# A change to a kernel

A Trainium2 kernel in raw Bass. Each change is traced through the code before it is run; then its result is given, and at the end why.

## The inputs

From the reference program:

~~~python
kernel_name = 'mk_conv_seq_d4_conv_nchw512_r4_ee6c19'
~~~

The reference program's inputs, by name, type and shape:

~~~text
x: float32 [16, 128, 32, 32]
L0_conv_qkv_w: float32 [384, 128]
L0_conv_qkv_b: float32 [384]
L0_conv_proj_w: float32 [128, 128]
L0_conv_proj_b: float32 [128]
L1_conv_s_B: float32 [4, 128, 32, 32]
L2_conv_pre_g: float32 [128]
L2_conv_pre_b: float32 [128]
L2_conv_norm_g: float32 [128]
L2_conv_norm_b: float32 [128]
L2_conv_post_g: float32 [128]
L2_conv_post_b: float32 [128]
L2_conv_pos_emb: float32 [1, 128, 32, 32]
L2_conv_wq: float32 [128, 128]
L2_conv_wk: float32 [128, 128]
L2_conv_wv: float32 [128, 128]
L2_conv_wq0: float32 [64, 128]
L2_conv_wq1: float32 [64, 128]
L2_conv_wk0: float32 [64, 128]
L2_conv_wk1: float32 [64, 128]
L2_conv_wv0: float32 [64, 128]
L2_conv_wv1: float32 [64, 128]
L2_conv_sa_w1: float32 [16, 128, 1, 1]
L2_conv_sa_b1: float32 [16]
L2_conv_sa_w2: float32 [16, 16, 3, 3]
L2_conv_sa_b2: float32 [16]
L2_conv_sa_w3: float32 [1, 16, 1, 1]
L2_conv_sa_b3: float32 [1]
L2_conv_ff_w1: float32 [128, 256]
L2_conv_ff_b1: float32 [128]
L2_conv_ff_w2: float32 [128, 128]
L2_conv_ff_b2: float32 [128]
L2_conv_out_w: float32 [128, 128]
L2_conv_out_b: float32 [128]
L3_conv_Wq: float32 [16, 128]
L3_conv_bq: float32 [16]
L3_conv_Wk: float32 [16, 128]
L3_conv_bk: float32 [16]
L3_conv_Wv: float32 [128, 128]
L3_conv_bv: float32 [128]
L3_conv_gamma: float32 [1]
~~~

## The kernel

This version passes the check below. Parts that the changes do not touch are left out, as marked.

~~~python
from contextlib import ExitStack
import numpy as np
import concourse.bass as bass
from concourse import mybir
F32 = mybir.dt.float32
ACT, ALU, AX = mybir.ActivationFunctionType, mybir.AluOpType, mybir.AxisListType
P = 128
NB = 16
SIDE = 32
N = SIDE * SIDE
KC = N // P
HEADS, HD = 8, P // 8
# ... lines 13 to 17 left out
    def __init__(self, k, p):
        self.k, self.p = k, p
# ... lines 20 to 28 left out
    def index(self):
        return (self.k * 2 + self.p) % NB
F16 = mybir.dt.float16
PRODUCTS = [(0, 0), (0, 1), (1, 0)]
REACH = 2.0 ** 15.9
STEP = 2.0 ** 15
LEAST = 1e-30
class Heads:
    def __init__(self, kind, n, first):
        self.kind, self.n, self.first = kind, n, first
        self.width = 32 if kind == "S" else 64
        self.twos = n // 2
SLOTS = 16
LEAD = 3
PLACES = {
    False: dict(score=0.12, values=0.13, evac=0.50, score2=0.60, maxima=(0.62, 0.99), lead=(3.0, 3.0), lowest=0.86, turn=1.48,
                load=-19.4, reach=-15.96, bound=-4.74, qk=(-3.04, -2.27, -0.19, 2.66), v=(1.75, 2.73), proj=(15.99, 17.54)),
    True: dict(score=0.01, values=0.12, evac=0.13, score2=0.14, rate=(1.79, 1.95, 1.41), lead=(5.35, 4.59, 7.74), lowest=0.17, turn=0.72,
               load=-26.48, reach=-44.42, bound=-21.92, qk=(-20.62, -17.56, 1.31, 1.34), v=(5.02, 12.31), dqk=(0.36, 4.41, 5.28, 9.56),
               dsum=11.93, proj=(25.58, 31.69), first=((-11.0, -3.0), (-3.0, 5.0), (5.0, 12.5), (12.5, 19.5), (19.5, 25.5)))}
def in_halves(mixed, b, g):
# ... lines 50 to 55 stand in the diff
        self.x, self.xc = [sb(f"style_x{i}", [P, N]) for i in range(STYLES)], [sb(f"style_xc{p}", [P, N]) for p in range(2)]
        self.xt, self.total = [sb(f"style_xt{p}", [P, 2, 512]) for p in range(2)], sb("style_total", [P, STYLES])
        self.raw, self.apart, self.apart_t = sb("style_raw", [P, STYLES]), sb("style_apart", [P, P]), sb("style_apart_t", [P, P])
        self.loaded = [sem(f"style_loaded{i}") for i in range(STYLES)]
        self.summed, self.minus_ready, self.centred, self.turned_ready = sem("style_summed"), sem("style_minus"), sem("style_centred"), sem("style_turned")
        self.copied, self.gram_ready, self.added = sem("style_copied"), sem("style_gram"), sem("style_added")
        self.end_step, self.end_turned, self.end_gram = sem("style_end_step"), sem("style_end_turned"), sem("style_end_gram")
def timetable(groups):
    n_g = len(groups)
    size = SLOTS * n_g
    mixed = any(g.kind == "D" for g in groups)
    at = []
    add = lambda time, *step: at.append((time, len(at), step))
    place = PLACES[mixed]
    for b in range(NB):
        start = b * size
        ahead = start - size
        add(ahead + place["load"], "load", b)
        if b == 0 or not mixed:
            add(ahead + place["reach"], "reach", b)
            add(ahead + place["bound"], "bound", b)
# ... lines 77 to 83 stand in the diff
        for i in range(6):
            add(made + 4.80 + i, "stackload", b, i)
        for i in range(2):
            add(ahead + place["v"][i], "v", b, i)
# ... lines 88 to 143 left out
        for when, kind in ((-8.0, "next_load"), (2.5, "next_silu"), (2.6, "next_linear"), (3.0, "next_stats")):
            add(end + when, kind, NB - 1)
        for when, kind in ((0.1, "next_group"), (0.2, "next_factors"), (0.3, "next_z")):
# ... lines 147 to 153 left out
        for n, (kind, i) in enumerate(STYLE):
            add(end + 3.6 + 0.05 * n, kind, NB - 1, i)
    return [step for _, _, step in sorted(at)]
def numbered(steps, **uses):
    n, out = 0, {}
    for step in steps:
        if step[0] in uses:
# ... lines 161 to 167 stand in the diff
    d_g = next((g for g, x in enumerate(groups) if x.kind == "D"), None)
    s_heads = sum(g.n for g in groups if g.kind == "S")
# ... lines 170 to 175 stand in the diff
    for b, g, begin, end in turns:
        smax_n[b, g, begin, end] = max(smax_n.values(), default=0) + (64 if end - begin == KC else 64 * groups[g].twos)
    parts_of = lambda b, g: [step for step in turns if step[:2] == (b, g)]
    pv_n = numbered(steps, pv=1)
# ... lines 180 to 183 left out
    for b in range(NB):
        for g, group in enumerate(groups):
# ... lines 186 to 193 stand in the diff
        po = pairs[3][:, 1, :]
        flat = lambda t: t.rearrange("p a b -> p (a b)")
        xin, x_loaded = early or (nx.x, sem("x_loaded"))
        xe = nx.xe if mixed else xin
        qkf = nx.qkf if mixed else sb("qkf", [P, 2, N])
        parts = [sb(f"parts{w}", [P, 2, N], F16) for w in range(2)]
        stack = [[sb(f"stack{w}{p}", [P, s_heads // 2, N], F16) for p in range(2)] for w in range(2)]
        vs = [sb(f"vs{p}", [P, KC, s_heads, 32]) for p in range(2)]
# ... lines 202 to 204 left out
        late = nx.late if mixed else sb("late", [P, N])
        mx = [sb(f"mx{p}", [P, 2, 2, KC, 2]) for p in range(2)]
        negm = [sb(f"negm{p}", [P, P]) for p in range(2)]
# ... lines 208 to 210 left out
        wide = sb("wide", [P, N])
# ... lines 212 to 214 left out
        largest, nothing = sb("largest", [P, n_w]), sb("nothing", [P, n_w])
        xm, wr = sb("xm", [P, 2]), sb("wr", [P, n_w])
        reach, over = sb("reach", [P, n_w]), sb("over", [P, n_w])
        power, rescale = sb("power", [P, 2]), sb("rescale", [P, 2])
        parted, balance, turned = sb("parted", [P, 2]), sb("balance", [P, 2]), sb("turned", [P, 2])
# ... lines 220 to 225 left out
            dmax = sb("dmax", [P, N], F16)
            sel = sb("sel", [P, P], F16)
            esum = [sb(f"esum{half}", [P, N])[:, :] for half in range(2)]
            dsum = sb("dsum", [P, 512])
        const_ready, weighed = sem("const_ready"), sem("weighed")
        res_loaded = sem("res_loaded")
        xm_ready, wr_ready, ratio_step, balanced = sem("xm_ready"), sem("wr_ready"), sem("ratio_step"), sem("balanced")
        turn_step, factored, scaled = sem("turn_step"), sem("factored"), sem("scaled")
        st_full, st_free, mr_full, mr_free = sem("st_full"), sem("st_free"), sem("mr_full"), sem("mr_free")
        split_step, q_split, dsplit_step, d_split = sem("split_step"), sem("q_split"), sem("dsplit_step"), sem("d_split")
        parts_stored, stack_ready = sem("parts_stored"), sem("stack_ready")
# ... lines 237 to 252 left out
        half_of = lambda t, half: t[:, 512 * half:512 * half + 512]
# ... lines 254 to 376 left out
        def _(pool):
# ... lines 378 to 383 left out
            for step in steps:
# ... lines 385 to 397 left out
                            mm = nc.gpsimd.tensor_tensor(shift[b % 2][:, w:w + 1], bias["qk"][w], factor[b % 2][:, w, 0:1], ALU.mult)
# ... lines 399 to 428 left out
                if kind == "norm":
# ... lines 430 to 436 left out
                    nc.gpsimd.tensor_tensor(mine[:, :], mine[:, :], wide[:, :], ALU.mult).then_inc(norm_done, 1)
        @block.tensor
        def _(pe):
            first_pair = next(step for step in steps if step[0] == "pair")
# ... lines 441 to 447 stand in the diff
                    slot = slot_of(n)
                    if n > 2:
                        pe.wait_ge(mr_free, n - 2)
# ... lines 451 to 461 left out
                    nc.tensor.matmul(bank_of(n), W["qk"][w], half_of(xin, half), start=True, stop=True).then_inc(st_full, 1)
                if kind == "dqk":
                    w, half = step[2:]
                    nc.tensor.matmul(bank_of(n), W["dqk"][w], half_of(xe if w == 0 else xin, half), start=True, stop=True).then_inc(st_full, 1)
# ... lines 466 to 592 left out
                        mm = nc.tensor.matmul(slot[:, 0, :], W["proj"][i], half_of(osb[p][i], step[2]), start=(i == 0), stop=(i == n_out - 1))
                    mm.then_inc(mr_full, 1)
        @block.scalar
        def _(act):
            for step in steps:
# ... lines 598 to 659 left out
                if kind == "evac":
# ... lines 661 to 665 left out
                    elif b > 1:
                        act.wait_ge(mr_full, mr_n["proj", b - 2, 1])
                    act.wait_ge(pv_done, pv_n["pv", b, g, half, KC - 1])
# ... lines 669 to 690 stand in the diff
                        nc.vector.memset(stack[1][p][64 * h + 32:64 * h + 64, :, :], STEP).then_inc(const_ready, 1)
                for p in range(2):
                    nc.vector.memset(vs[p][:, :, 0:4, 16:32], 0.0)
                    nc.vector.memset(vs[p][:, :, 4:8, 0:16], 0.0)
# ... lines 695 to 878 left out
        for name, late in stages:
# ... lines 880 to 892 left out
def before(b, n=1):
    return not (isinstance(b.k, int) and 2 * b.k + b.p - n < 0)
def statistics(nc, tag, shared, x_in, images, mean, cov):
    with ExitStack() as ctx:
        sb = lambda name, shape: ctx.enter_context(nc.sbuf_tensor(f"{tag}_{name}", shape, F32))
        sem = lambda name: nc.alloc_semaphore(f"{tag}_{name}")
# ... lines 899 to 906 left out
        turned = [[pairs[p][:, h, :] for h in range(2)] for p in range(2)]
# ... lines 908 to 967 left out
                    nc.gpsimd.tensor_tensor(dst, minus[b.parity][:, :], shared["zero"], ALU.subtract).then_inc(end_copied, 1)
# ... lines 969 to 1012 left out
def root_factors():
    low, high, out = LEAST_ROOT, 1.0, []
    while high - low > CLOSE:
        top = max(((high * high + high * low + low * low) / 3.0) ** 0.5, TOP_SHARE * high)
        raw = [s * (3.0 * top * top - s * s) for s in (low, high, top)]
        b = 2.0 / (raw[2] + min(raw[:2]))
# ... lines 1019 to 1025 stand in the diff
        gain *= first / 2.0
    last = len(factors) - 1
    with ExitStack() as ctx:
        sb = lambda name, shape: ctx.enter_context(nc.sbuf_tensor(f"w_{name}", shape, F32))
        sem = lambda name: nc.alloc_semaphore(f"w_{name}")
# ... lines 1031 to 1035 left out
        ratio = sb("ratio", [P, 1])
        root = sb("root", [P, 1])
        power = sb("power", [P, 1])
        ridge = sb("ridge", [P, P])
        yz = sb("yz", [P, 2, 2, P])
# ... lines 1041 to 1046 stand in the diff
            sem("ratio_ready"), sem("root_ready"), sem("product"), sem("moved"), sem("offset_made"))
        block = ctx.enter_context(nc.Block())
        @block.vector
        def _(dve):
            nc.vector.memset(power[:, :], 0.5).then_inc(ratio_ready, 1)
# ... lines 1052 to 1080 left out
            nc.vector.tensor_scalar(move, p_end[:, 0:P], root[:, :], gain * gain, ALU.mult, ALU.mult).then_inc(moved, 1)
            dve.wait_ge(offset_made, 1)
# ... lines 1083 to 1088 stand in the diff
        def _(act):
# ... lines 1090 to 1094 left out
        def _(pe):
# ... lines 1096 to 1114 left out
    def __init__(self, sb, name, gain, shift):
        self.parts = [sb(f"{name}_parts{p}", [P, 12]) for p in range(2)]
        self.pair = [sb(f"{name}_pair{p}", [P, 2]) for p in range(2)]
        self.group = [sb(f"{name}_group{p}", [P, 2]) for p in range(2)]
        self.var = [sb(f"{name}_var{p}", [P, 1]) for p in range(2)]
        self.rstd = [sb(f"{name}_rstd{p}", [P, 1]) for p in range(2)]
        self.a = [sb(f"{name}_a{p}", [P, 1]) for p in range(2)]
        self.b = [sb(f"{name}_b{p}", [P, 1]) for p in range(2)]
        self.gain, self.shift = gain, shift
# ... lines 1124 to 1126 left out
    at = lambda n: b.times(GN_STEPS, n)
# ... lines 1128 to 1136 left out
    at = lambda n: b.times(GN_STEPS, n)
# ... lines 1138 to 1144 left out
    at = lambda n: b.times(GN_STEPS, n)
# ... lines 1146 to 1151 left out
GATE_STEPS = {
    "load": -3.00, "hstore": 0.20, "nstore": 2.90, "gstore": 3.15,
    "move": 0.89, "group1": 1.14, "conv1": 2.13, "group2": 2.54, "conv2": 3.08, "conv3": 3.64,
    "hidden": 0.77, "norm1": 1.65, "th1": 2.25, "u1": 2.51, "th2": 3.23, "norm2": 3.54, "th3": 3.55,
    "pow1": 0.28, "add": 1.24, "pow2": 2.23,
# ... lines 1157 to 1164 stand in the diff
        sem = lambda name: nc.alloc_semaphore(f"g_{name}")
# ... lines 1166 to 1172 stand in the diff
        gated, normed = ring("gated", 2, [P, N]), ring("normed", 2, [P, N])
        power, gain, rest, less = sb("power", [P, 1]), sb("gain", [P, 2]), sb("rest", [P, 4]), sb("less", [96, 1])
        parts, pair, minus = ring("parts", 2, [P, 12]), ring("pair", 2, [P, 2]), ring("minus", 2, [P, 2])
        var, rstd = ring("var", 2, [P, 1]), ring("rstd", 2, [P, 1])
        scale, shift = [ring(f"scale{n}", 2, [P, 1]) for n in range(2)], [ring(f"shift{n}", 2, [P, 1]) for n in range(2)]
        affine = [(V["c_pre_g"], V["c_pre_b"]), (V["c_norm_g"], V["c_norm_b"])]
        p_h, p_s1, p_s3, small = shared["bank_pairs"]
        p_s2, p_group = small[:, 0, 0:256], [small[:, 1, 2 * n:2 * n + 2] for n in range(2)]
        flat = lambda t: t.rearrange("p a b -> p (a b)")
        const_ready, edge_ready, pos_loaded, x0_loaded = sem("const_ready"), sem("edge_ready"), sem("pos_loaded"), [sem(f"x0_loaded{i}") for i in range(3)]
        h_made, hid_ready = sem("h_made"), sem("hid_ready")
# ... lines 1184 to 1186 left out
        field_ready, s2_made, th2_ready, u2_ready, s2_ready = sem("field_ready"), sem("s2_made"), sem("th2_ready"), sem("u2_ready"), sem("s2_ready")
# ... lines 1188 to 1193 stand in the diff
        def _(sp):
            sp.dma_start(x0[0][:, :], x_in[0]).then_inc(x0_loaded[0], 16)
            sp.dma_start(pos[:, :], pos_in).then_inc(pos_loaded, 16)
            for step, b in steps:
# ... lines 1198 to 1201 left out
                if step == "hstore":
                    sp.wait_ge(hid_ready, b + 1)
                    sp.dma_start(h_out[b], hid[b % 3][:, :]).then_inc(hid_stored[b % 3], 16)
                if step == "nstore":
                    sp.wait_ge(normed_ready, b + 1)
                    sp.dma_start(normed_out[b], normed[b % 2][:, :]).then_inc(normed_stored[b % 2], 16)
# ... lines 1208 to 1213 stand in the diff
                sp.wait_ge(gated_stored[i], 8 * NB)
                sp.wait_ge(normed_stored[i], 8 * NB)
        @block.gpsimd
        def _(pool):
            pool.wait_ge(const_ready, 1)
            pool.wait_ge(pos_loaded, 16)
            for step, b in steps:
                if step in ("pow1", "pow2"):
                    n = step == "pow2"
                    pool.wait_ge(norm_step[n], chain * b + 6)
                    nc.gpsimd.tensor_tensor(rstd[n][:, :], var[n][:, :], power[:, :], ALU.pow).then_inc(powed[n], 1)
# ... lines 1225 to 1230 stand in the diff
            for step, b in steps:
                if step == "move":
# ... lines 1233 to 1271 left out
                if step == "conv3":
# ... lines 1273 to 1275 left out
                    for first in range(2):
                        for side in range(2):
                            rows = slice(64 * side, 64 * side + 64)
# ... lines 1279 to 1284 stand in the diff
                if step == "hidden":
# ... lines 1286 to 1289 left out
                if step == "norm1":
# ... lines 1291 to 1293 left out
                    nc.scalar.activation(xs[b % 3][:, :], hid[b % 3][:, :], ACT.Identity, bias=shift[0][b % 2][:, :],
                                         scale=scale[0][b % 2][:, :]).then_inc(xs_scaled, 1)
# ... lines 1296 to 1310 left out
                if step == "th3":
                    act.wait_ge(s3_made, b + 1)
                    nc.scalar.activation(flat(p_s3), flat(p_s3), ACT.Tanh, bias=halves[2], scale=0.5).then_inc(th3_ready, 1)
                if step == "norm2":
                    act.wait_ge(norm_step[1], chain * b + 8)
                    if b > 1:
# ... lines 1317 to 1322 stand in the diff
            for i in range(2):
                nc.vector.memset(field[i][:, :, :], 0.0).then_inc(const_ready, 1)
            nc.vector.tensor_scalar(less[:, :], V["c_s1b"], -1.0, None, ALU.mult).then_inc(const_ready, 1)
            dve.wait_ge(const_ready, 4)
# ... lines 1327 to 1332 stand in the diff
                mm = nc.vector.tensor_reduce(rest[:, i:i + 1], add, AX.X, ALU.max, apply_absolute_value=True)
            mm.then_inc(most_step, 1)
            dve.wait_ge(pos_loaded, 16)
            nc.vector.tensor_reduce(rest[:, 2:3], pos[:, :], AX.X, ALU.max, apply_absolute_value=True).then_inc(most_step, 1)
            dve.wait_ge(most_step, 2)
            nc.vector.tensor_tensor(rest[:, 3:4], rest[:, 1:2], rest[:, 2:3], ALU.add).then_inc(most_step, 1)
            nc.vector.scalar_tensor_tensor(out=normed_most, in0=gain[:, 0:1], scalar=MOST_GN, in1=rest[:, 0:1], op0=ALU.mult, op1=ALU.add)
            dve.wait_ge(most_step, 3)
# ... lines 1341 to 1347 stand in the diff
                if step in ("stat1", "stat2"):
                    src = (hid, xs)[n][b % 3]
                    dve.wait_ge(*((xs_ready, b + 1) if n else (hid_ready, b + 1)))
                    nc.vector.bn_stats(parts[n][:, 0:6], src[:, 0:512]).then_inc(norm_step[n], 1)
# ... lines 1352 to 1394 left out
                if step == "gated":
                    dve.wait_ge(th3_ready, b + 1)
                    if b > 1:
# ... lines 1398 to 1403 stand in the diff
    SCORE, VALUES, PIECE, MAXIMA = 0.05, 0.2, 0.5, 0.8
    for b in range(NB):
        start = 8 * b
        add(start - 34, "load", b)
        add(start - 31, "silu", b)
        for half in range(2):
# ... lines 1410 to 1431 left out
        for half in range(2):
# ... lines 1433 to 1443 left out
OPENED = {("load", 0), ("load", 1), ("silu", 0), ("w23", 0, 0), ("w23", 0, 1), ("stats", 0), ("group", 0), ("factors", 0), ("z", 0)}
class Opening:
    def __init__(self, sb, sem, M, V, early_x, half_b1, w23, b23, ff_in, h_in):
        steps = closing_steps()
        self.st_n, self.mr_n = numbered(steps, w23=1, qk=1, score=2), numbered(steps, group=1, bound=1, v=1, pair=1, turn=1, dsum=1)
        self.x, self.xe, self.late = sb("next_x", [P, N])[:, :], sb("next_xe", [P, N])[:, :], sb("next_late", [P, N])[:, :]
        self.osb = [sb(f"next_osb{i}", [P, N])[:, :] for i in range(2)]
        self.qkf, self.dqf = sb("next_qkf", [P, 2, N])[:, :, :], sb("next_dqf", [P, 2, N])[:, :, :]
        self.ff, self.h = [self.x, early_x[:, :]], [self.xe, self.qkf[:, 0, :]]
        self.th, self.u, self.s = self.qkf[:, 1, :], self.dqf[:, 0, :], self.dqf[:, 1, :]
        self.fin, self.hb, self.z = self.osb[0], self.osb[1], self.late
        self.norm = GroupNorm(sb, "next_g", V["c_post_g"], V["c_post_b"])
        self.minus_half = sb("next_minus_half", [P, 1])
        self.mean4, self.half_b1, self.b1, self.w23, self.b23, self.ff_in, self.h_in = M["mean4"], half_b1, V["c_ff_b1"], w23, b23, ff_in, h_in
        self.ff_loaded, self.h_loaded = [sem(f"next_ff_loaded{p}") for p in range(2)], [sem(f"next_h_loaded{p}") for p in range(2)]
        self.st_full, self.st_free, self.mr_full, self.mr_free = sem("next_st_full"), sem("next_st_free"), sem("next_mr_full"), sem("next_mr_free")
        self.th_ready, self.u_ready, self.s_ready = sem("next_th_ready"), sem("next_u_ready"), sem("next_s_ready")
        self.gn_step, self.begun, self.rstd = sem("next_gn_step"), sem("next_begun"), sem("next_rstd")
        self.hb_ready, self.z_ready, self.weighed = sem("next_hb_ready"), sem("next_z_ready"), sem("next_weighed")
def closing(nc, M, V, shared, half_b1, w23, b23, ff_in, h_in, out, scratch, nx):
    zero, ident, ones = (shared[n] for n in ("zero", "ident", "ones"))
    steps = closing_steps()
# ... lines 1466 to 1470 left out
    with ExitStack() as ctx:
        sb = lambda name, shape, dt=F32: ctx.enter_context(nc.sbuf_tensor(f"d_{name}", shape, dt))
        sem = lambda name: nc.alloc_semaphore(f"d_{name}")
# ... lines 1474 to 1478 left out
        flat = lambda t: t.rearrange("p a b -> p (a b)")
        steps = [step for step in steps if step not in OPENED]
        ff, h = nx.ff, nx.h
# ... lines 1482 to 1485 left out
        largest, nothing, wr = sb("largest", [P, 2]), sb("nothing", [P, 2]), sb("wr", [P, 2])
        xm, over, reach = sb("xm", [P, 1]), sb("over", [P, 2]), sb("reach", [P, 2])
        parted, balance, turned = sb("parted", [P, 1]), sb("balance", [P, 1]), sb("turned", [P, 1])
        factor, shift = pair("factor", [64, 1]), pair("shift", [64, 1])
        qkf, parts = sb("qkf", [64, N]), sb("parts", [64, 2, N], F16)
        stack = [[sb(f"stack{w}{i}", [P, N], F16) for i in range(3)] for w in range(2)]
# ... lines 1492 to 1494 left out
        mx, negm = pair("mx", [P, KC, 2]), pair("negm", [P, P])
        top, low = sb("top", [KC, P], F16), sb("low", [KC, P], F16)
        dsum, sums_t, inverse = sb("dsum", [64, 512]), pair("sums", [P, KC]), pair("inverse", [P, KC])
        osb, wide, zb, y = pair("osb", [P, N]), sb("wide", [P, N]), pair("zb", [P, N]), pair("y", [P, N])
        gv = sb("gv", [P, 1])
        const_ready, weighed = sem("const_ready"), nx.weighed
        ff_loaded, h_loaded = nx.ff_loaded, nx.h_loaded
        st_full, st_free, mr_full, mr_free = nx.st_full, nx.st_free, nx.mr_full, nx.mr_free
        th_ready, u_ready, s_ready = nx.th_ready, nx.u_ready, nx.s_ready
        gn_step, begun, rstd, hb_ready, z_ready = nx.gn_step, nx.begun, nx.rstd, nx.hb_ready, nx.z_ready
        xm_ready, wr_ready, ratio_step, balanced = sem("xm_ready"), sem("wr_ready"), sem("ratio_step"), sem("balanced")
        turn_step, factored, scaled = sem("turn_step"), sem("factored"), sem("scaled")
        split_step, q_split, stack_ready = sem("split_step"), sem("q_split"), sem("stack_ready")
# ... lines 1508 to 1920 left out
def program(nc, x, style, pos, mats, vecs, at, vat, out, scratch):
    with ExitStack() as ctx:
        sb = lambda name, shape: ctx.enter_context(nc.sbuf_tensor(name, shape, F32))
        sem = lambda name: ctx.enter_context(nc.semaphore(name))
# ... lines 1925 to 1936 left out
        bank_pairs = [ctx.enter_context(nc.psum_tensor(f"banks{i}", [P, 2, 512], F32))[:, :, :] for i in range(4)]
# ... lines 1938 to 1968 left out
        with nc.cleanup_on_exit():
            attend(
                nc, "a", [Heads("S", 4, 0), Heads("S", 4, 4)], shared,
# ... lines 1972 to 1977 stand in the diff
            move = sb("move", [P, P])[:, :]
# ... lines 1979 to 1999 stand in the diff
    import concourse.bacc as _bacc
    from concourse.bass_utils import run_bass_kernel_spmd as _run
    i = {name: np.asarray(a) for name, a in inputs.items()}
# ... lines 2003 to 2013 left out
    between = lambda name, shape, dt: nc.dram_tensor(name, shape, dt, kind="Internal").ap()
# ... lines 2015 to 2020 left out
~~~

## The check

Each version is built for the chip and then run in the instruction-level simulator with its race detector on. The run must end, and the outputs must be finite and agree with the reference within bounds. A version can fail by a data race, a semaphore race, a deadlock, NaN or inf, wrong values, a read of memory that it has not written, or a refusal by the build. The simulator fills memory that was never written with NaN and refuses most reads of bytes that still belong to an earlier tile.

## Change 1, to the kernel above

~~~diff
--- before.py
+++ after.py
@@ -50,6 +50,28 @@
     return mixed and b == 0 and g < 2
 STYLE = [("style_shift", 0), ("style_shift", 1), ("style_turn", 0), ("style_shift", 2), ("style_turn", 1), ("style_gram", 0), ("style_shift", 3),
          ("style_turn", 2), ("style_gram", 1), ("style_turn", 3), ("style_gram", 2), ("style_gram", 3), ("style_apart", 0), ("style_end", 0)]
+FIRST = {("load", 0), ("load", 1), ("reach", 0), ("bound", 0), ("ratio", 0), ("scales", 0), ("split", 0), ("stackstore", 0), ("dsplit", 0),
+         *((kind, 0, w, half) for kind in ("qk", "dqk") for w in range(2) for half in range(2)),
+         *(("stackload", 0, i) for i in range(6)), *(("v", 0, i) for i in range(2))}
+class Front:
+    def __init__(self, sb, sem, W, scale_s, scale_d, x_in, xe_in, halves):
+        half = lambda name, *shape: sb(name, [P, *shape], F16)
+        self.tiles = {}
+        for name, tile in (
+                *((f"parts{w}", half(f"first_parts{w}", 2, N)) for w in range(2)),
+                *((f"dparts{w}0", half(f"first_dparts{w}", 2, N)) for w in range(2)),
+                *((f"stack{w}{p}", half(f"first_stack{w}{p}", 4, N)) for w, p in ((0, 0), (1, 0), (1, 1))),
+                *((f"vs{p}", sb(f"first_vs{p}", [P, KC, 8, 32], F32)) for p in range(2)), ("vd0", sb("first_vd0", [P, KC, P], F32)),
+                *((f"negm{p}", sb(f"first_negm{p}", [P, P], F32)) for p in range(2)), ("wide", sb("first_wide", [P, N], F32)),
+                ("dmax", half("first_dmax", N)), ("sel", half("first_sel", P)),
+                *((name, sb(f"first_{name}", [P, 4], F32)) for name in ("largest", "nothing", "wr", "reach", "over")),
+                *((name, sb(f"first_{name}", [P, 2], F32)) for name in ("power", "rescale", "parted", "balance", "turned", "shift0")),
+                ("factor0", sb("first_factor0", [P, 2, 2], F32))):
+            self.tiles[name] = tile
+        self.sems = {name: sem(f"first_{name}") for name in (
+            "x_loaded", "weighed", "wr_ready", "ratio_step", "balanced", "turn_step", "factored", "scaled", "st_full", "st_free", "mr_full", "mr_free",
+            "split_step", "q_split", "dsplit_step", "d_split", "parts_stored", "stack_ready")}
+        self.W, self.rescale, self.x_in, self.xe_in, self.halves = W, (scale_s, scale_d), x_in, xe_in, halves
 class Style:
     def __init__(self, sb, sem, x_in, mean, cov):
         self.x_in, self.mean, self.cov = x_in, mean, cov
@@ -77,7 +99,8 @@
             add(ahead + place["bound"] + 0.01, "ratio", b)
             add(ahead + place["bound"] + 0.80, "scales", b)
         for i in range(4):
-            add(ahead + place["qk"][i], "qk", b, i // 2, i % 2)
+            begin = max(place["qk"][i], (-8.0, -6.0)[i]) if mixed and b == 1 and i < 2 else place["qk"][i]
+            add(ahead + begin, "qk", b, i // 2, i % 2)
         made = ahead + place["qk"][3]
         add(made + 0.25, "split", b)
         add(made + 2.80, "stackstore", b)
@@ -161,7 +184,7 @@
             n += uses[step[0]]
             out[step] = n
     return out
-def attend(nc, tag, groups, shared, W, x_in, xe_in, res_in, out, scratch, scale_s, scale_d, bias, most, final, early=None, nx=None, styles=None):
+def attend(nc, tag, groups, shared, W, x_in, xe_in, res_in, out, scratch, scale_s, scale_d, bias, most, final, early=None, nx=None, styles=None, front=None):
     zero, ident, ones = (shared[n] for n in ("zero", "ident", "ones"))
     n_g = len(groups)
     mixed = any(g.kind == "D" for g in groups)
@@ -170,6 +193,8 @@
     steps = timetable(groups)
     st_n = numbered(steps, qk=1, dqk=1, score=2)
     mr_n = numbered(steps, bound=1, v=1, pair=1, turn=1, dsum=1, proj=1)
+    if front is not None:
+        steps = [step for step in steps if step not in FIRST]
     turns = [step[1:] for step in steps if step[0] == "turn"]
     turn_n = {step: n + 1 for n, step in enumerate(turns)}
     smax_n = {}
@@ -186,8 +211,9 @@
             wides += 64
             wide_n[b, g] = wides
     with ExitStack() as ctx:
-        sb = lambda name, shape, dt=F32: ctx.enter_context(nc.sbuf_tensor(f"{tag}_{name}", shape, dt))
-        sem = lambda name: nc.alloc_semaphore(f"{tag}_{name}")
+        tiles, sems = (front.tiles, front.sems) if front is not None else ({}, {})
+        sb = lambda name, shape, dt=F32: tiles[name] if name in tiles else ctx.enter_context(nc.sbuf_tensor(f"{tag}_{name}", shape, dt))
+        sem = lambda name: sems[name] if name in sems else nc.alloc_semaphore(f"{tag}_{name}")
         pairs = shared["bank_pairs"]
         mr = [pairs[0], pairs[1]]
         st = [pairs[2][:, 0, :], pairs[2][:, 1, :], pairs[3][:, 0, :]]
@@ -441,7 +467,7 @@
             for step in steps:
                 kind, b = step[:2]
                 p = b % 2
-                if step == first_pair:
+                if step == first_pair and front is None:
                     pe.wait_ge(const_ready, 7 + 3 * mixed)
                 if step in mr_n:
                     n = mr_n[step]
@@ -669,22 +695,23 @@
                     nc.scalar.activation(half_of(home(p, g), half), po, ACT.Copy).then_inc(evacuated, 1)
         @block.vector
         def _(dve):
-            nc.vector.memset(power[:, :], 0.5).then_inc(weighed, 1)
-            nc.vector.memset(rescale[:, 0:1], scale_s).then_inc(weighed, 1)
-            nc.vector.memset(rescale[:, 1:2], scale_d).then_inc(weighed, 1)
-            weights = W["qk"] + ([W["dqk"][1], W["dqk"][0]] if mixed else [])
-            for i, w in enumerate(weights):
-                mm = nc.vector.tensor_reduce(largest[:, i:i + 1], w, AX.X, ALU.max, apply_absolute_value=True)
-            mm.then_inc(weighed, 1)
-            if "qk" in bias:
-                for w in range(2):
-                    mm = nc.vector.tensor_reduce(nothing[:, w:w + 1], bias["qk"][w], AX.X, ALU.max, apply_absolute_value=True)
+            if front is None:
+                nc.vector.memset(power[:, :], 0.5).then_inc(weighed, 1)
+                nc.vector.memset(rescale[:, 0:1], scale_s).then_inc(weighed, 1)
+                nc.vector.memset(rescale[:, 1:2], scale_d).then_inc(weighed, 1)
+                weights = W["qk"] + ([W["dqk"][1], W["dqk"][0]] if mixed else [])
+                for i, w in enumerate(weights):
+                    mm = nc.vector.tensor_reduce(largest[:, i:i + 1], w, AX.X, ALU.max, apply_absolute_value=True)
                 mm.then_inc(weighed, 1)
-            else:
-                nc.vector.memset(nothing[:, :], LEAST).then_inc(weighed, 1)
-            dve.wait_ge(weighed, 5)
-            nc.vector.tensor_scalar(nothing[:, :], nothing[:, :], LEAST, None, ALU.add).then_inc(weighed, 1)
-            dve.wait_ge(weighed, 6)
+                if "qk" in bias:
+                    for w in range(2):
+                        mm = nc.vector.tensor_reduce(nothing[:, w:w + 1], bias["qk"][w], AX.X, ALU.max, apply_absolute_value=True)
+                    mm.then_inc(weighed, 1)
+                else:
+                    nc.vector.memset(nothing[:, :], LEAST).then_inc(weighed, 1)
+                dve.wait_ge(weighed, 5)
+                nc.vector.tensor_scalar(nothing[:, :], nothing[:, :], LEAST, None, ALU.add).then_inc(weighed, 1)
+                dve.wait_ge(weighed, 6)
             def constants():
                 for p in range(2):
                     for h in range(2):
@@ -1019,7 +1046,7 @@
         out.append((3.0 * top * top * b, b))
         low, high = b * min(raw[:2]), b * raw[2]
     return out
-def whiten(nc, M, shared, mean, cov, move, offset):
+def whiten(nc, M, shared, mean, cov, move, offset, front):
     factors, gain, take = root_factors(), 1.0, []
     for first, third in factors:
         take.append(-gain * gain * third / first)
@@ -1041,6 +1068,7 @@
         t = sb("t", [P, 2, P])
         p_trace, p_end = [shared["bank_pairs"][2][:, i, :] for i in range(2)]
         p_t, p_yz = [[shared["bank_pairs"][n][:, i, 0:2 * P] for i in range(2)] for n in range(2)]
+        zeroed = sem("zeroed")
         setup, diagonal_ready, trace_ready = sem("setup"), sem("diagonal_ready"), sem("trace_ready")
         zy_made, t_ready, yz_made, yz_ready = ([sem(f"{name}{s}") for s in range(2)] for name in ("zy_made", "t_ready", "yz_made", "yz_ready"))
         ratio_ready, root_ready, product, moved, offset_made = (
@@ -1083,6 +1111,26 @@
             nc.vector.tensor_tensor(offset, mean[1], p_trace[:, 0:1], ALU.subtract).then_inc(moved, 1)
         @block.gpsimd
         def _(pool):
+            tiles = front.tiles
+            for p in range(2):
+                nc.gpsimd.memset(tiles[f"negm{p}"][:, :], 0.0)
+                nc.gpsimd.memset(tiles[f"vs{p}"][:, :, 0:4, 16:32], 0.0)
+                nc.gpsimd.memset(tiles[f"vs{p}"][:, :, 4:8, 0:16], 0.0).then_inc(zeroed, 1)
+            nc.gpsimd.memset(tiles["wide"][:, :], 0.0)
+            nc.gpsimd.memset(tiles["dmax"][:, :], 0.0)
+            nc.gpsimd.memset(tiles["sel"][:, :], 0.0).then_inc(zeroed, 1)
+            pool.wait_ge(zeroed, 3)
+            for p in range(2):
+                nc.gpsimd.memset(tiles[f"vs{p}"][:, :, 0:4, 16:17], 1.0)
+                nc.gpsimd.memset(tiles[f"vs{p}"][:, :, 4:8, 0:1], 1.0).then_inc(zeroed, 1)
+            pool.wait_ge(zeroed, 5)
+            for h in range(2):
+                nc.gpsimd.memset(tiles["sel"][64 * h:64 * h + 2, :], STEP).then_inc(zeroed, 1)
+                pool.wait_ge(zeroed, 6 + h)
+            for p in range(2):
+                for h in range(2):
+                    nc.gpsimd.memset(tiles[f"stack1{p}"][64 * h + 32:64 * h + 64, :, :], STEP).then_inc(zeroed, 1)
+                    pool.wait_ge(zeroed, 8 + 2 * p + h)
             pool.wait_ge(ratio_ready, 2)
             nc.gpsimd.tensor_tensor(root[:, :], ratio[:, :], power[:, :], ALU.pow).then_inc(root_ready, 1)
         @block.scalar
@@ -1157,8 +1205,16 @@
     "stat1": 1.09, "aggr1": 1.12, "pair1": 1.20, "minus1": 1.45, "nvar1": 1.50, "var1": 1.52, "scale1": 1.62, "shift1": 1.63,
     "stat2": 2.20, "aggr2": 2.27, "pair2": 2.40, "minus2": 2.53, "nvar2": 2.56, "var2": 2.67, "field": 2.89, "scale2": 2.90,
     "shift2": 2.91, "u2": 3.28, "s2": 3.42, "gated": 4.03}
-def gate(nc, M, V, shared, halves, move, offset, x_in, pos_in, h_out, normed_out, gated_out, most):
-    steps = [(step, b) for _, b, step in sorted((when + b, b, step) for step, when in GATE_STEPS.items() for b in range(NB))]
+FRONT_ORDER = [(False, 0), (False, 1), (True, 0), (True, 1)]
+FIRST_STEPS = [
+    (-9.0, "first_load"), (-8.745, "first_ratio"), (-8.0, "first_reach"), (-7.9, "first_bound"), (-7.0, "first_scales"),
+    (0.95, "first_qk0"), (1.05, "first_qk1"), (1.25, "first_split0"), (1.26, "first_dqk0"), (1.70, "first_split1"), (1.71, "first_dqk1"),
+    (1.80, "first_store0"), (2.10, "first_store1"), (2.24, "first_dsplit0"), (2.35, "first_v0"), (2.40, "first_stack"), (2.50, "first_v1"),
+    (2.70, "first_dsplit1"), (2.80, "first_next")]
+def gate(nc, M, V, shared, halves, move, offset, x_in, pos_in, h_out, normed_out, gated_out, most, nx, front):
+    at = [(when + b, b, step) for step, when in GATE_STEPS.items() for b in range(NB)]
+    at += [(when + NB - 1, NB - 1, step) for when, step in FIRST_STEPS]
+    steps = [(step, b) for _, b, step in sorted(at)]
     groups = [(step, b) for step, b in steps if step in ("group1", "group2")]
     with ExitStack() as ctx:
         sb = lambda name, shape: ctx.enter_context(nc.sbuf_tensor(f"g_{name}", shape, F32))
@@ -1166,7 +1222,7 @@
         ring = lambda name, n, shape: [sb(f"{name}{i}", shape) for i in range(n)]
         half_of = lambda t, half: t[:, 512 * half:512 * half + 512]
         x0, hid, xs = ring("x0", 3, [P, N]), ring("hid", 3, [P, N]), ring("xs", 3, [P, N])
-        pos = sb("pos", [P, N])
+        pos = nx.late
         th1, u1 = ring("th1", 2, [96, N]), ring("u1", 2, [96, N])
         field = ring("field", 2, [96, SIDE + 2, SIDE])
         th2, u2, s2 = ring("th2", 2, [P, 256]), ring("u2", 2, [P, 256]), ring("s2", 2, [P, 256])
@@ -1188,6 +1244,12 @@
         s3_made, th3_ready, gated_ready, normed_ready = sem("s3_made"), sem("th3_ready"), sem("gated_ready"), sem("normed_ready")
         gated_stored, normed_stored = [sem(f"gated_stored{i}") for i in range(2)], [sem(f"normed_stored{i}") for i in range(2)]
         most_step = sem("most_step")
+        tiles, sems = front.tiles, front.sems
+        f_parts, f_dparts = [tiles["parts0"], tiles["parts1"]], [tiles["dparts00"], tiles["dparts10"]]
+        f_largest, f_nothing, f_over, f_reach, f_wr = (tiles[name] for name in ("largest", "nothing", "over", "reach", "wr"))
+        f_power, f_rescale, f_parted, f_balance, f_turned = (tiles[name] for name in ("power", "rescale", "parted", "balance", "turned"))
+        f_factor, f_shift = tiles["factor0"], tiles["shift0"]
+        p_bound = small[:, 1, 4:8]
         block = ctx.enter_context(nc.Block())
         chain = 8
         @block.sync
@@ -1208,6 +1270,30 @@
                 if step == "gstore":
                     sp.wait_ge(gated_ready, b + 1)
                     sp.dma_start(gated_out[b], gated[b % 2][:, :]).then_inc(gated_stored[b % 2], 16)
+                if step == "first_load":
+                    sp.wait_ge(normed_stored[0], 16)
+                    sp.dma_start(nx.x, front.x_in[0]).then_inc(sems["x_loaded"], 16)
+                    sp.wait_ge(gated_stored[0], 16)
+                    sp.dma_start(nx.xe, front.xe_in[0]).then_inc(sems["x_loaded"], 16)
+                if step in ("first_store0", "first_store1"):
+                    w = int(step[-1])
+                    sp.wait_ge(sems["q_split"], w + 1)
+                    sp.dma_start(front.halves[w].rearrange("t p n -> p t n"), f_parts[w][:, :, :]).then_inc(sems["parts_stored"], 16)
+                if step == "first_stack":
+                    sp.wait_ge(sems["parts_stored"], 32)
+                    for w in range(2):
+                        for t in range(3):
+                            src = front.halves[w][PRODUCTS[t][w]].rearrange("(i two d) n -> two d i n", two=2, d=HD)
+                            for h in range(2):
+                                row = 64 * h + 16 * t
+                                sp.dma_start(tiles[f"stack{w}0"][row:row + 16, :, :], src[h]).then_inc(sems["stack_ready"], 16)
+                if step == "first_next":
+                    sp.wait_ge(sems["mr_full"], 3)
+                    sp.wait_ge(sems["st_full"], 8)
+                    sp.wait_ge(normed_stored[1], 16)
+                    sp.dma_start(nx.x, front.x_in[1]).then_inc(sems["x_loaded"], 16)
+                    sp.wait_ge(gated_stored[1], 16)
+                    sp.dma_start(nx.xe, front.xe_in[1]).then_inc(sems["x_loaded"], 16)
             for i in range(3):
                 sp.wait_ge(hid_stored[i], 16 * len(range(i, NB, 3)))
             for i in range(2):
@@ -1225,6 +1311,28 @@
                 if step == "add":
                     pool.wait_ge(xs_scaled, b + 1)
                     nc.gpsimd.tensor_tensor(xs[b % 3][:, :], xs[b % 3][:, :], pos[:, :], ALU.add).then_inc(xs_ready, 1)
+                if step == "first_ratio":
+                    pool.wait_ge(sems["weighed"], 6)
+                    pool.wait_ge(sems["mr_free"], 1)
+                    nc.gpsimd.tensor_tensor(f_parted[:, :], f_reach[:, 1:3], f_over[:, 0:4:3], ALU.mult).then_inc(sems["ratio_step"], 1)
+                    pool.wait_ge(sems["ratio_step"], 1)
+                    nc.gpsimd.tensor_tensor(f_parted[:, :], f_parted[:, :], f_rescale[:, :], ALU.mult).then_inc(sems["ratio_step"], 1)
+                    pool.wait_ge(sems["ratio_step"], 2)
+                    nc.gpsimd.tensor_tensor(f_balance[:, :], f_parted[:, :], f_power[:, :], ALU.pow).then_inc(sems["balanced"], 1)
+                if step == "first_scales":
+                    pool.wait_ge(sems["factored"], 2)
+                    for w in range(2):
+                        mm = nc.gpsimd.tensor_tensor(f_shift[:, w:w + 1], shared["zero"], shared["zero"], ALU.add)
+                    mm.then_inc(sems["scaled"], 1)
+                if step in ("first_split0", "first_split1", "first_dsplit0", "first_dsplit1"):
+                    w, wide = int(step[-1]), step.startswith("first_d")
+                    src, dst = (nx.dqf, f_dparts[w]) if wide else (nx.qkf, f_parts[w])
+                    begun, done = (sems["dsplit_step"], sems["d_split"]) if wide else (sems["split_step"], sems["q_split"])
+                    nought = shared["zero"].to_broadcast([P, N])
+                    pool.wait_ge(sems["st_free"], 2 * FRONT_ORDER.index((wide, w)) + 2)
+                    nc.gpsimd.tensor_tensor(dst[:, 0, :], src[:, w, :], nought, ALU.add).then_inc(begun, 1)
+                    pool.wait_ge(begun, w + 1)
+                    nc.gpsimd.tensor_tensor(dst[:, 1, :], src[:, w, :], dst[:, 0, :], ALU.subtract).then_inc(done, 1)
         @block.tensor
         def _(pe):
             pe.wait_ge(edge_ready, 2)
@@ -1279,6 +1387,30 @@
                             mm = nc.tensor.matmul(p_s3[:, side, 256 * first:256 * first + 256], M[f"c_s3{first}"][rows, :], s2[b % 2][rows, :],
                                                   start=True, stop=True)
                     mm.then_inc(s3_made, 1)
+                if step == "first_bound":
+                    pe.wait_ge(sems["wr_ready"], 1)
+                    nc.tensor.matmul(p_bound, shared["ones"], f_wr[:, :], start=True, stop=True).then_inc(sems["mr_full"], 1)
+                if step in ("first_qk0", "first_qk1", "first_dqk0", "first_dqk1"):
+                    w, wide = int(step[-1]), step.startswith("first_d")
+                    weight, src = (front.W["dqk"][w], (nx.xe, nx.x)[w]) if wide else (front.W["qk"][w], nx.x)
+                    pe.wait_ge(sems["x_loaded"], 32)
+                    for half in range(2):
+                        before_it = FRONT_ORDER.index((wide, w)) * 2 + half
+                        if before_it < 2:
+                            pe.wait_ge(hid_ready, NB)
+                        else:
+                            pe.wait_ge(sems["st_free"], before_it - 1)
+                        nc.tensor.matmul(p_h[:, half, :], weight, half_of(src, half), start=True, stop=True).then_inc(sems["st_full"], 1)
+                if step in ("first_v0", "first_v1"):
+                    i = int(step[-1])
+                    if i == 0:
+                        pe.wait_ge(sems["st_free"], 8)
+                    else:
+                        pe.wait_ge(sems["mr_free"], 2)
+                    for c in range(4):
+                        block_x = nx.x[:, P * (4 * i + c):P * (4 * i + c) + P]
+                        mm = nc.tensor.matmul(p_h[:, c // 2, 256 * (c % 2):256 * (c % 2) + 256], block_x, front.W["v"], start=True, stop=True)
+                    mm.then_inc(sems["mr_full"], 1)
         @block.scalar
         def _(act):
             for step, b in steps:
@@ -1317,6 +1449,17 @@
                         act.wait_ge(normed_stored[b % 2], 16 * (b // 2))
                     nc.scalar.activation(normed[b % 2][:, :], xs[b % 3][:, :], ACT.Identity, bias=shift[1][b % 2][:, :],
                                          scale=scale[1][b % 2][:, :]).then_inc(normed_ready, 1)
+                if step in ("first_qk0", "first_qk1", "first_dqk0", "first_dqk1"):
+                    w, wide = int(step[-1]), step.startswith("first_d")
+                    act.wait_ge(sems["scaled"], 1)
+                    for half in range(2):
+                        act.wait_ge(sems["st_full"], FRONT_ORDER.index((wide, w)) * 2 + half + 1)
+                        if wide:
+                            mm = nc.scalar.activation(nx.dqf[:, w, 512 * half:512 * half + 512], p_h[:, half, :], ACT.Identity, scale=f_factor[:, w, 1:2])
+                        else:
+                            mm = nc.scalar.activation(nx.qkf[:, w, 512 * half:512 * half + 512], p_h[:, half, :], ACT.Identity,
+                                                      bias=f_shift[:, w:w + 1], scale=f_factor[:, w, 0:1])
+                        mm.then_inc(sems["st_free"], 1)
         @block.vector
         def _(dve):
             nc.vector.memset(power[:, :], -0.5).then_inc(const_ready, 1)
@@ -1327,6 +1470,15 @@
             for half in range(2):
                 edges = p_s1[0:96, half, :].rearrange("p (y x) -> p y x", x=SIDE)[:, :, 0:SIDE:SIDE - 1]
                 nc.vector.tensor_copy(edges, less[:, :].rearrange("p (a b) -> p a b", b=1).to_broadcast([96, SIDE // 2, 2])).then_inc(edge_ready, 1)
+            nc.vector.memset(f_power[:, :], 0.5).then_inc(sems["weighed"], 1)
+            for i in range(2):
+                nc.vector.memset(f_rescale[:, i:i + 1], front.rescale[i]).then_inc(sems["weighed"], 1)
+            for i, w in enumerate((*front.W["qk"], front.W["dqk"][1], front.W["dqk"][0])):
+                mm = nc.vector.tensor_reduce(f_largest[:, i:i + 1], w, AX.X, ALU.max, apply_absolute_value=True)
+            mm.then_inc(sems["weighed"], 1)
+            nc.vector.memset(f_nothing[:, :], LEAST).then_inc(sems["weighed"], 1)
+            dve.wait_ge(sems["weighed"], 5)
+            nc.vector.tensor_scalar(f_nothing[:, :], f_nothing[:, :], LEAST, None, ALU.add).then_inc(sems["weighed"], 1)
             normed_most, gated_most = most
             for i, (factor, add) in enumerate((affine[1], affine[0])):
                 nc.vector.tensor_reduce(gain[:, i:i + 1], factor, AX.X, ALU.max, apply_absolute_value=True)
@@ -1341,7 +1493,7 @@
             nc.vector.scalar_tensor_tensor(out=gated_most, in0=gain[:, 1:2], scalar=MOST_GN, in1=rest[:, 3:4],
                                            op0=ALU.mult, op1=ALU.add).then_inc(most_step, 1)
             dve.wait_ge(most_step, 4)
-            nc.vector.tensor_scalar(gated_most, gated_most, 2.0, None, ALU.mult)
+            nc.vector.tensor_scalar(gated_most, gated_most, 2.0, None, ALU.mult).then_inc(most_step, 1)
             for step, b in steps:
                 n = step.endswith("2")
                 at = chain * b
@@ -1398,6 +1550,36 @@
                         dve.wait_ge(gated_stored[b % 2], 16 * (b // 2))
                     nc.vector.scalar_tensor_tensor(out=gated[b % 2][:, :], in0=flat(p_s3), scalar=1.0, in1=xs[b % 3][:, :],
                                                    op0=ALU.add, op1=ALU.mult).then_inc(gated_ready, 1)
+                if step == "first_reach":
+                    dve.wait_ge(most_step, 5)
+                    dve.wait_ge(sems["weighed"], 6)
+                    for w in range(4):
+                        mm = nc.vector.scalar_tensor_tensor(out=f_wr[:, w:w + 1], in0=f_largest[:, w:w + 1], scalar=most[w // 3], in1=f_nothing[:, w:w + 1],
+                                                            op0=ALU.mult, op1=ALU.add)
+                    mm.then_inc(sems["wr_ready"], 1)
+                if step == "first_bound":
+                    dve.wait_ge(sems["mr_full"], 1)
+                    nc.vector.reciprocal(f_over[:, :], p_bound)
+                    nc.vector.tensor_copy(f_reach[:, :], p_bound).then_inc(sems["mr_free"], 1)
+                if step == "first_scales":
+                    dve.wait_ge(sems["balanced"], 1)
+                    nc.vector.reciprocal(f_turned[:, :], f_balance[:, :]).then_inc(sems["turn_step"], 1)
+                    nc.vector.scalar_tensor_tensor(out=f_factor[:, 0, :], in0=f_over[:, 0:4:3], scalar=REACH, in1=f_balance[:, :],
+                                                   op0=ALU.mult, op1=ALU.min).then_inc(sems["factored"], 1)
+                    dve.wait_ge(sems["turn_step"], 1)
+                    nc.vector.tensor_tensor(f_turned[:, :], f_turned[:, :], f_rescale[:, :], ALU.mult).then_inc(sems["turn_step"], 1)
+                    dve.wait_ge(sems["turn_step"], 2)
+                    nc.vector.scalar_tensor_tensor(out=f_factor[:, 1, :], in0=f_over[:, 1:3], scalar=REACH, in1=f_turned[:, :],
+                                                   op0=ALU.mult, op1=ALU.min).then_inc(sems["factored"], 1)
+                if step in ("first_v0", "first_v1"):
+                    i = int(step[-1])
+                    blocks = slice(4 * i, 4 * i + 4)
+                    dve.wait_ge(sems["mr_full"], i + 2)
+                    by_chunk = flat(p_h).rearrange("p (c w) -> p c w", c=4)
+                    nc.vector.tensor_copy(tiles["vd0"][:, blocks, :], by_chunk[:, :, P:2 * P])
+                    nc.vector.tensor_copy(tiles["vs0"][:, blocks, 0:4, 0:16], by_chunk[:, :, 0:64].rearrange("p c (h d) -> p c h d", d=HD))
+                    nc.vector.tensor_copy(tiles["vs0"][:, blocks, 4:8, 16:32],
+                                          by_chunk[:, :, 64:128].rearrange("p c (h d) -> p c h d", d=HD)).then_inc(sems["mr_free"], 1)
 def closing_steps():
     at = []
     add = lambda time, *step: at.append((time, len(at), step))
@@ -1972,6 +2154,14 @@
                 {"qk": [M["a_q"], M["a_k"]], "v": M["a_v"], "proj": [M["a_proj"]]},
                 x, None, x, scratch["y0"], scratch, head_scale, 0.0,
                 {"qk": [V["a_qb"], V["a_kb"]], "out": a_out}, None, "bias", early, None, (style, mean[1], cov_style))
+        late_stages = ctx.enter_context(ExitStack())
+        late_sb = lambda name, shape, dt=F32: late_stages.enter_context(nc.sbuf_tensor(name, shape, dt))
+        late_sem = lambda name: late_stages.enter_context(nc.semaphore(name))
+        nx = Opening(late_sb, late_sem, M, V, early[0], half_b1, w23, b23, scratch["ff"], scratch["h"])
+        w_second = {"qk": [M["c_q"], M["c_k"]], "v": M["c_v"], "dqk": [M["c_dq"], M["c_dk"]], "proj": [M["c_ff0"], M["c_ff2"]]}
+        first_stages = ctx.enter_context(ExitStack())
+        first_sb = lambda name, shape, dt: first_stages.enter_context(nc.sbuf_tensor(name, shape, dt))
+        front = Front(first_sb, lambda name: first_stages.enter_context(nc.semaphore(name)), w_second, float(HD) ** -0.5, 0.5 * 64.0 ** -0.5, scratch["sh"], scratch["se"], scratch["halves"])
         with ExitStack() as inner:
             sb = lambda name, shape: inner.enter_context(nc.sbuf_tensor(name, shape, F32))
             covs = [sb("cov_content", [P, P])[:, :], cov_style]
@@ -1979,21 +2169,17 @@
             with nc.cleanup_on_exit():
                 statistics(nc, "b", shared, scratch["y0"], NB, mean[0], covs[0])
             with nc.cleanup_on_exit():
-                whiten(nc, M, shared, mean, covs, move, offset)
+                whiten(nc, M, shared, mean, covs, move, offset, front)
             with nc.cleanup_on_exit():
                 gate(nc, M, V, shared, halves + [V["c_s2b"]], move, offset, scratch["y0"], pos,
-                     scratch["h"], scratch["sh"], scratch["se"], most)
-        late_stages = ctx.enter_context(ExitStack())
-        nx = Opening(lambda name, shape: late_stages.enter_context(nc.sbuf_tensor(name, shape, F32)),
-                     lambda name: late_stages.enter_context(nc.semaphore(name)),
-                     M, V, early[0], half_b1, w23, b23, scratch["ff"], scratch["h"])
+                     scratch["h"], scratch["sh"], scratch["se"], most, nx, front)
         with nc.cleanup_on_exit():
             attend(
                 nc, "c", [Heads("S", 4, 0), Heads("S", 4, 4), Heads("D", 2, 0)], shared,
-                {"qk": [M["c_q"], M["c_k"]], "v": M["c_v"], "dqk": [M["c_dq"], M["c_dk"]],
-                 "proj": [M["c_ff0"], M["c_ff2"]]},
+                w_second,
                 scratch["sh"], scratch["se"], None, scratch["ff"], scratch, float(HD) ** -0.5,
-                0.5 * 64.0 ** -0.5, {}, most, "plain", None, nx)
+                0.5 * 64.0 ** -0.5, {}, most, "plain", None, nx, None, front)
+        first_stages.close()
         with nc.cleanup_on_exit():
             closing(nc, M, V, shared, half_b1, w23, b23, scratch["ff"], scratch["h"], out, scratch, nx)
 def kernel(**inputs):
~~~

### Trace

1. Hunks in order.
 - `FIRST` and `Front` name front steps of batch 0 and the load of batch 1, a tile table and 18 semaphores.
 - The timetable delays `qk` of b = 1, i < 2, to -8 and -6.
 - `attend` gains `front`, filters its steps after numbering, and takes tiles and semaphores by name. The PE wait on `const_ready` and the DVE prologue become conditional.
 - `whiten` gains Pool memsets counted by `zeroed`.
 - `gate` gains 19 timed steps, `pos = nx.late`, `p_bound = small[:, 1, 4:8]`, and code on SP, Pool, PE, ACT and DVE.
 - `most_step` gains a fifth increment.
 - `program` allocates `nx` and `front` before `statistics` and closes `front` after `attend`.

2. `zeroed` in `whiten`. Each p increments on its third memset (1, 2), and sel gives 3. `wait_ge(zeroed, 3)` precedes the ones in columns 16:17 and 0:1, which bring 5. The sel rows give 6 and 7, with waits `6 + h`. Stack memsets give 8, 9, 10, 11 with waits `8 + 2 * p + h`. The counts are exact. Rewriting the zeroed columns crosses Pool instructions only on the same partitions, and after a wait. Start partitions are 0, 32, 64 and 96. All targets are SBUF, so Pool may write them.

3. Space in gate. Opening takes about 36 KiB: x, xe, late, two osb, and two 8 KiB tiles. Front takes parts 8, dparts 8, stacks 24, vs 16, vd 4, negm 1, wide 4, dmax 2, sel 0.25: about 67 KiB. Gate's rings are 36 + 16 + 8.5 + 6 + 16 = 82.5 KiB, with pos no longer among them. That is about 186 of about 208 KiB. The weights and `early` are allocated in left-out lines, so the total cannot be formed.

4. Weights and bound. `weighed` goes 1, 2, 3, 4, 5, wait 5, then 6. `first_reach` waits `most_step` 5 and `weighed` 6. The largest order is q, k, dk, dq; `most[w // 3]` gives the gated bound only to w = 3, the dq weight, which reads xe. `f_over[:, 0:4:3]` is (q, dq), and `[1:3]` is (k, dk). Factor rows therefore match `f_factor[:, w, 0:1]` and `[w, 1:2]`.

5. Does `p_bound` collide with `p_group` in the same bank? Times are +15, so reach is 7.0 and bound 7.1. PE waits `wr_ready`, set by DVE after all its earlier work, including pair1 of b=5 (6.20) and pair2 of b=4 (6.40). Between 7.0 and 7.1 DVE has only stat1 of b=6 (7.09), which reads SBUF, then waits `mr_full` 1. PE's next group is group1 of b=6 at 7.14. Its wait is in left-out lines, but the statistic it multiplies comes from aggr1 at 7.12, after DVE's two reads of `p_bound`. The earlier group2 of b=4 (6.54) is consumed by pair2 before reach. No concurrent access to the bank appears.

6. Does the early Pool wait deadlock? `first_ratio` stands at 6.255 and waits `mr_free` 1 from DVE at 7.1. Pool before it: pow2 b=4 (6.23), add b=5 (6.24). Pool behind it: pow1 b=6 (6.28), which needs var1 at 7.52 anyway. DVE up to 7.1 needs pow1 b=5 (5.28) for scale1 at 6.62 and pow2 b=4 for scale2 at 6.90; both precede the ratio. Stat2 b=5, needing add b=5, is at 7.20. PE up to 7.1 holds conv2 b=4 (7.08), fed by field b=4 at 6.89. The chain advances. Pool's scales step sits behind pow1 b=7, which needs DVE 8.52, but DVE's scales step needs only `balanced`, so this is not a cycle.

7. SP first load at 6.0 follows load b=9 by the tuple tie-break. Could `normed_stored[0] >= 16` be met by a mix of stores 0 and 2? `norm2` of b=2 waits 16 before rewriting the slot, so store 2 is issued only once store 0 has all 16. The same guard before `gated` covers `gated_stored`. Both x loads share `x_loaded`, but readers wait for the sum, 32.

8. Projections. Order is qk0 15.95, qk1 16.05, dqk0 16.26, dqk1 16.71 on PE and ACT. The first two halves wait `hid_ready` 16, after move b=15 (15.89) has been evacuated. Half n of 2 to 7 waits `st_free` n - 1, the release of n - 2, which used the same bank: n = 2 waits 1, n = 7 waits 6. ACT waits `st_full` 1 to 8. Neighbouring halves lie in different banks. ACT waits `scaled`, which follows `factored` 2, so both factor rows and the shifts exist.

9. Splits wait `st_free` 2, 4, 6, 8, matching `FRONT_ORDER`. The second instruction of each waits `begun` w + 1 before reading the rounded half. Pool order places add b=15 (16.24) first; it needs norm1 (16.65), which ACT reaches because ACT's projections need PE alone. Pow2 b=15 (17.23) stands before dsplit0 and needs var2 (17.67); before that DVE waits for v0 and v1 at 17.35 and 17.50, which need `st_free` 8 and `mr_free` 2, not the splits. No loop.

10. Values. PE v0 waits all eight evacuations, writes four 256-column pieces in two banks, then sets `mr_full` 2. DVE copies and sets `mr_free` 2, and v1 waits exactly that. A second start=True in a bank clears bits, not data (the Trainium skill, PSUM — Partial Sum Buffer), so the finished piece survives. Copies land in columns 0:16 and 16:32, away from the ones.

11. DMAs. Stores wait `q_split` 1 and 2; the stack waits `parts_stored` 32, the full sum. It then issues 12 DMAs, 192 increments. Rows 32:48 of stack10 were memset in the earlier block. `first_next` waits `mr_full` 3 and `st_full` 8, so PE's reads of nx.x and nx.xe have ended.

12. Handover. Before filtering, numbering gives bound 1, v 2 and 3, and eight st entries for batch 0; the delayed qk of b=1 comes at -8, still after batch 0's last dqk near -38. Front leaves st 8, mr 3 and x_loaded 64, which agrees. All removed prologue results (largest, nothing, power, rescale) have front tiles.

13. `constants()` remains defined, while its PE wait is dropped. Were it still called in the second attend, its stack1 memsets would race or erase. The call is in left-out lines; whether it hangs on a filtered step such as bound 0 cannot be seen. Front does initialise negm, vs, wide, dmax, sel and stack1. Other `const_ready` waits are also unseen, as is what `nc.semaphore` leaves on release before `closing` reuses numbers.

14. `pos = nx.late`: the DMA writes it, add reads it, and no front step touches it. `attend` uses late only after this block.

15. Weighing. No printed line yields a fault. The riskiest new access is `p_bound` inside the group bank, closed by PE's `wr_ready` wait and DVE's `mr_full` wait. Remaining risk lies in SBUF space and the unseen `constants()` call. The forecast is a pass.

Verdict before the run: it passes the check (chance of passing: 73 in 100).

### Result

The version passed the check. It also gave the right result on a Trainium2 chip.

## Why change 1 passed

A near version failed with a data race:

~~~text
RaceCondition: Serialization hazard (Pool instruction with Q7 core 4 writing SBUF partitions 64-79 then Pool instruction with Q7 core 0 writing SBUF partitions 64-79): the earlier instruction is Pool instruction #194 and engine Pool is only synchronized with Pool instructions through #190 when the current instruction issues; two Q7 cores both reading, or both writing, the same 16 SBUF partitions at the same time can corrupt data and hang the Pool engine (seen on trn2 hardware). Make the Pool engine wait for the earlier instruction's completion before it issues the current one.
Earlier instruction:
[cut]
~~~

From that version to this one:

~~~diff
--- before.py
+++ after.py
@@ -1123,10 +1123,13 @@
             for p in range(2):
                 nc.gpsimd.memset(tiles[f"vs{p}"][:, :, 0:4, 16:17], 1.0)
-                nc.gpsimd.memset(tiles[f"vs{p}"][:, :, 4:8, 0:1], 1.0)
+                nc.gpsimd.memset(tiles[f"vs{p}"][:, :, 4:8, 0:1], 1.0).then_inc(zeroed, 1)
+            pool.wait_ge(zeroed, 5)
             for h in range(2):
-                nc.gpsimd.memset(tiles["sel"][64 * h:64 * h + 2, :], STEP)
+                nc.gpsimd.memset(tiles["sel"][64 * h:64 * h + 2, :], STEP).then_inc(zeroed, 1)
+                pool.wait_ge(zeroed, 6 + h)
             for p in range(2):
                 for h in range(2):
-                    nc.gpsimd.memset(tiles[f"stack1{p}"][64 * h + 32:64 * h + 64, :, :], STEP)
+                    nc.gpsimd.memset(tiles[f"stack1{p}"][64 * h + 32:64 * h + 64, :, :], STEP).then_inc(zeroed, 1)
+                    pool.wait_ge(zeroed, 8 + 2 * p + h)
             pool.wait_ge(ratio_ready, 2)
             nc.gpsimd.tensor_tensor(root[:, :], ratio[:, :], power[:, :], ALU.pow).then_inc(root_ready, 1)
@@ -1205,6 +1208,6 @@
 FRONT_ORDER = [(False, 0), (False, 1), (True, 0), (True, 1)]
 FIRST_STEPS = [
-    (-9.0, "first_load"), (-8.0, "first_reach"), (-7.9, "first_bound"), (-7.4, "first_ratio"), (-7.0, "first_scales"),
-    (0.80, "first_qk0"), (1.02, "first_qk1"), (1.25, "first_split0"), (1.26, "first_dqk0"), (1.70, "first_split1"), (1.71, "first_dqk1"),
+    (-9.0, "first_load"), (-8.745, "first_ratio"), (-8.0, "first_reach"), (-7.9, "first_bound"), (-7.0, "first_scales"),
+    (0.95, "first_qk0"), (1.05, "first_qk1"), (1.25, "first_split0"), (1.26, "first_dqk0"), (1.70, "first_split1"), (1.71, "first_dqk1"),
     (1.80, "first_store0"), (2.10, "first_store1"), (2.24, "first_dsplit0"), (2.35, "first_v0"), (2.40, "first_stack"), (2.50, "first_v1"),
     (2.70, "first_dsplit1"), (2.80, "first_next")]
~~~

The place that could most easily have broken is the row of Pool memsets in `whiten`. They change their start partition between instructions. The ones memsets on `vs` start at 0, so core 4 writes partitions 64-79. `tiles["sel"][64 * h:64 * h + 2, :]` at h = 1 starts at 64, so core 0 writes there.

The message names exactly that order, core 4 and then core 0, on 64-79. Four ones memsets follow `pool.wait_ge(zeroed, 3)`, so with Pool synchronized through #190, #194 is the last `vs` ones memset. Of the memsets after it, only the second `sel` memset puts core 0 on 64-79. In the near version no wait stood between `pool.wait_ge(zeroed, 3)` and the last `stack1` memset.

Here the ones memsets raise `zeroed` to 5 and `pool.wait_ge(zeroed, 5)` holds `sel`. Then `6 + h` gives 6 and 7. The `stack1` memsets, which start at 32 or 96, raise it to 8, 9, 10 and 11, and a wait for that count follows each. Each shift of start partition thus follows a completed instruction.

The deciding rule, cores counted from the operand's start, comes from the message. The Trainium skill's GPSIMD Engine Reference adds that consecutive Pool instructions are no barrier between Q7 cores.

The trace in hindsight. The forecast was right. Step 2 decided it: its counts of 5, 6, 7 and 8 to 11 recount correctly, and it lists starts 0, 32, 64 and 96. It never says that a new start hands the same partitions to another core, which is what the waits guard.

Step 5 is false at "DVE has only stat1 of b=6": `gated` of b = 3 also falls there, at 4.03 + 3 = 7.03. It reads `p_s3`, outside the small bank. Step 5's claim that group2 is consumed by pair2 is a guess about left-out lines, and the printed times (`pair2` 2.40, `group2` 2.54) suggest the reverse, that pair2 feeds group2. Step 9 is false at "ACT's projections need PE alone": they also wait for `scaled`, which Pool raises. That step stands at 8.0, well before the splits, so the conclusion of no loop is unchanged.

Steps 3 and 13 left the space total and the `constants()` call open. The pass shows that the build fits and that no unseen call broke this run.

To carry over. When Pool instructions on overlapping partitions start at different partitions, work out which core writes each group of 16 and check that Pool waits for the earlier instruction's completion, even when the two write different tiles.
